# Step order of the final attention unit (the `LAST` schedule): softmax, transposes, probability-value products and dense jobs interleaved anew

A Trainium2 kernel in raw Bass, reviewed for correctness before it was run.

## The reference

~~~python
import numpy as np
import jax
import jax.numpy as jnp
def _softmax(x, axis=-1):
    return jax.nn.softmax(x, axis=axis)
def _gelu(x):
    return jax.nn.gelu(x, approximate=True)
def _silu(x):
    return jax.nn.silu(x)
def _sigmoid(x):
    return jax.nn.sigmoid(x)
def _layernorm(x, axis=-1, eps=1e-05):
    m = jnp.mean(x, axis=axis, keepdims=True)
    v = jnp.var(x, axis=axis, keepdims=True)
    return (x - m) / jnp.sqrt(v + eps)
def _scatter_add(tgt, idx, src, axis=0):
    return tgt.at[idx].add(src)
def _segment_sum(src, seg, n):
    return jax.ops.segment_sum(src, seg, n)
kernel_name = 'mk_lm_tower_d1_tok_ids4096_r4_5703ee'
def setup_inputs(seed: int=0):
    np.random.seed(seed)
    _w = jnp.asarray
    def _rec_inputs():
        import jax
        import jax.numpy as jnp
        _rk = jax.random.key(seed)
        x = jax.random.randint(jax.random.fold_in(_rk, 1), (4, 512), 0, 50399, jnp.int32)
        return x
    x = _rec_inputs()
    def _L0_tok_setup():
        import jax, jax.numpy as jnp
        import numpy as np
        SHARDS = 8
        VOCAB = 12600
        VS = VOCAB // SHARDS
        D = 1024
        SEQ = 512
        B = 4
        key = jax.random.key(seed)
        k1, k2, k3 = jax.random.split(key, 3)
        x = jax.random.randint(k1, (B, SEQ), 0, VOCAB, dtype=jnp.int32)
        kernel = jax.random.normal(k2, (SHARDS, VS, D), jnp.float32) * (1.0 / np.sqrt(VOCAB))
        bias = jnp.zeros((D,), jnp.float32)
        pos_emb = jax.random.normal(k3, (SEQ, D), jnp.float32) * 0.02
        return {'x': x, 'kernel': kernel, 'bias': bias, 'pos_emb': pos_emb}
    _L0_tok_all = _L0_tok_setup()
    _L0_tok_in = {k: v for k, v in _L0_tok_all.items() if k in ('kernel', 'bias', 'pos_emb')}
    del _L0_tok_all
    def _L0_attn_setup():
        import jax, jax.numpy as jnp
        import numpy as np
        B, S, EMB = (2, 512, 1024)
        NHEADS, KVHEADS, HEAD_D = (32, 8, 128)
        SPLITS = (NHEADS * HEAD_D, KVHEADS * HEAD_D, KVHEADS * HEAD_D)
        key = jax.random.key(seed)
        k1, k2, k3 = jax.random.split(key, 3)
        q = jax.random.normal(k1, (B, S, EMB), dtype=jnp.float32)
        w_qkv = jax.random.normal(k2, (sum(SPLITS), EMB), dtype=jnp.float32) * 0.02
        w_dense = jax.random.normal(k3, (EMB, NHEADS * HEAD_D), dtype=jnp.float32) * 0.02
        return {'q': q, 'w_qkv': w_qkv, 'w_dense': w_dense}
    _L0_attn_all = _L0_attn_setup()
    _L0_attn_in = {k: v for k, v in _L0_attn_all.items() if k in ('w_qkv', 'w_dense')}
    del _L0_attn_all
    def _L0_ffn_setup():
        import jax, jax.numpy as jnp
        import numpy as np
        B, L, H, Dh, M = (4, 512, 16, 64, 256)
        D = H * Dh
        key = jax.random.key(seed)
        kx, ku, kd, kp = jax.random.split(key, 4)
        x = jax.random.normal(kx, (B, L, D), dtype=jnp.float32)
        up = jax.random.normal(ku, (H, Dh, M), dtype=jnp.float32)
        down = jax.random.normal(kd, (H, M, Dh), dtype=jnp.float32)
        perm = jax.random.permutation(kp, D)
        return {'x': x, 'up': up, 'down': down, 'perm': perm}
    _L0_ffn_all = _L0_ffn_setup()
    _L0_ffn_in = {k: v for k, v in _L0_ffn_all.items() if k in ('up', 'down', 'perm')}
    del _L0_ffn_all
    return {'x': x, 'L0_tok_kernel': _L0_tok_in['kernel'], 'L0_tok_bias': _L0_tok_in['bias'], 'L0_tok_pos_emb': _L0_tok_in['pos_emb'], 'L0_attn_w_qkv': _L0_attn_in['w_qkv'], 'L0_attn_w_dense': _L0_attn_in['w_dense'], 'L0_ffn_up': _L0_ffn_in['up'], 'L0_ffn_down': _L0_ffn_in['down'], 'L0_ffn_perm': _L0_ffn_in['perm']}
def reference(x, L0_tok_kernel, L0_tok_bias, L0_tok_pos_emb, L0_attn_w_qkv, L0_attn_w_dense, L0_ffn_up, L0_ffn_down, L0_ffn_perm):
    import jax
    import jax.numpy as jnp
    def _L0_tok_ref(x, kernel, bias, pos_emb):
        import jax, jax.numpy as jnp
        import numpy as np
        SHARDS = 8
        VOCAB = 12600
        VS = VOCAB // SHARDS
        D = 1024
        SEQ = 512
        B = 4
        shards, vs, d = kernel.shape
        starts = jnp.arange(shards, dtype=x.dtype) * vs
        def step(acc, shard):
            start, W = shard
            idx = jnp.clip(x - start, 0, vs - 1)
            return (acc + W[idx], None)
        acc0 = jnp.zeros(x.shape + (d,), kernel.dtype)
        out, _ = jax.lax.scan(step, acc0, (starts, kernel))
        out = out + shards * bias + pos_emb
        return out
    def _L0_attn_ref(q, w_qkv, w_dense):
        import jax, jax.numpy as jnp
        import numpy as np
        B, S, EMB = (2, 512, 1024)
        NHEADS, KVHEADS, HEAD_D = (32, 8, 128)
        SPLITS = (NHEADS * HEAD_D, KVHEADS * HEAD_D, KVHEADS * HEAD_D)
        Bq, Sq, _ = q.shape
        qkv = q @ w_qkv.T
        qs, ks, vs = jnp.split(qkv, np.cumsum(SPLITS)[:-1], axis=-1)
        G = NHEADS // KVHEADS
        qh = qs.reshape(Bq, Sq, KVHEADS, G, HEAD_D)
        kh = ks.reshape(Bq, Sq, KVHEADS, HEAD_D)
        vh = vs.reshape(Bq, Sq, KVHEADS, HEAD_D)
        scale = 1.0 / jnp.sqrt(jnp.float32(HEAD_D))
        scores = jnp.einsum('bskgd,btkd->bkgst', qh, kh) * scale
        causal = jnp.tril(jnp.ones((Sq, Sq), dtype=bool))
        scores = jnp.where(causal, scores, jnp.finfo(scores.dtype).min)
        probs = jax.nn.softmax(scores, axis=-1)
        attn = jnp.einsum('bkgst,btkd->bskgd', probs, vh)
        attn = attn.reshape(Bq, Sq, NHEADS * HEAD_D)
        return attn @ w_dense.T
    def _L0_ffn_ref(x, up, down, perm):
        import jax, jax.numpy as jnp
        import numpy as np
        B, L, H, Dh, M = (4, 512, 16, 64, 256)
        D = H * Dh
        b, l, Dm = x.shape
        h, d = (up.shape[0], up.shape[1])
        unperm = jnp.argsort(perm)
        t = x.reshape(b * l, Dm)
        t = t[:, perm]
        t = t.reshape(b * l, h, d)
        t = jnp.einsum('bhd,hdm->bhm', t, up)
        t = jax.nn.gelu(t, approximate=False)
        t = jnp.einsum('bhm,hmd->bhd', t, down)
        t = t.reshape(b * l, h * d)
        t = t[:, unperm]
        out = t.reshape(b, l, Dm)
        return out
    h = _L0_tok_ref(x, L0_tok_kernel, L0_tok_bias, L0_tok_pos_emb)
    h = h + _L0_attn_ref(_layernorm(h, axis=-1), L0_attn_w_qkv, L0_attn_w_dense)
    h = h + _L0_ffn_ref(_layernorm(h, axis=-1), L0_ffn_up, L0_ffn_down, L0_ffn_perm)
    return h
_drawn_inputs = setup_inputs
def setup_inputs(seed=0):
    import zlib
    import numpy as np
    out = dict(_drawn_inputs(seed))
    spreads = {'L0_tok_bias': (0.0, 0.1)}
    factors = {'L0_tok_pos_emb': 3.367}
    for name, (base, spread) in spreads.items():
        noise = np.random.default_rng([zlib.crc32(name.encode()), seed]).standard_normal(out[name].shape)
        drawn = base * np.exp(spread * noise) if base else spread * noise
        out[name] = jnp.asarray(drawn.astype(out[name].dtype))
    for name, factor in factors.items():
        out[name] = (out[name] * factor).astype(out[name].dtype)
    return out
~~~

## The kernel before

This version failed with a data race:

~~~text
RaceCondition: Single-core race (core 0)
READ(pt_hi) without proper synchronization with prior op WRITE(pt_hi) which is Activation instruction #2391, but this READ is only synchronized with Activation instructions through #2390.
Prior Instruction I-22782 : ACT Activation wait:S[tpb_full]>=159 out=[dt.float32r@pt_hi_set+512:[[2304, 128], [1, 384]]] in=[dt.float32@tp_set+512:[[1024, 128], [1, 384]], 0, 1, 0] func=ActivationFunctionType.Copy 
Current Instruction I-17317 :  PE Matmult out=[dt.float32@pv_set+128:[[512, 128], [1, 384]]] in=[dt.float32r@pt_hi_set+512:[[2304, 128], [1, 384]], dt.float32r@v_hi_set+128:[[512, 128], [1, 128]]] start_tensor_calc=False stop_tensor_calc=False tile_size=(128, 128) tile_position=(0, 0) 
~~~

Parts that the change does not touch are left out, as marked.

~~~python
from collections import namedtuple
from contextlib import ExitStack
import concourse.bass as bass
from concourse import mybir
F32 = mybir.dt.float32
F32R = mybir.dt.float32r
BF16 = mybir.dt.bfloat16
I32 = mybir.dt.int32
U32 = mybir.dt.uint32
ALU = mybir.AluOpType
ACT = mybir.ActivationFunctionType
P = 128
B, S, E = 4, 512, 1024
G, HQ, D = 8, 4, 128
KT = E // P
TT = S // P
SHARDS, VS = 8, 1575
VOCAB = SHARDS * VS
HEADS, DH, MH = 16, 64, 256
PAIRS = HEADS // 2
EDGE = 2 * (SHARDS - 1) + 1
SCALE = float(D) ** -0.5
EPS = 1e-5
LOWEST = -3.0e38
RAW, RW = 4, 11
P_OFF = [0, 128, 384, 768]
P_LEN = 1280
SC_AT = [(0, 0), (0, 256), (1, 0), (2, 0)]
PT_OFF = [0, 512, 896]
PT_LEN = 1152
Step = namedtuple("Step", "kind b g i")
FIRST = ("S0 N0 Q2 H0 H1 Ta0 H2 Tb0 S1 Q3 H3 N1 H4 H5 Ta1 H6 Tb1 S2 H7 Q0 N2 PV0 Ta2 Tb2 S3 PV1 K N3 Q1 Ta3 "
         "PV2 Tb3 V PV3 VT")
MID = ("S0 N0 Q2 D0 Ta0 D1 Tb0 S1 N1 Q3 D2 Ta1 D3 Tb1 S2 D4 D5 N2 D6 D7 PV0 Ta2 Q0 Tb2 S3 PV1 K N3 Q1 Ta3 "
       "PV2 Tb3 V PV3 VT")
STATS = ("S0 N0 Q2 D0 Ta0 D1 Tb0 S1 N1 Q3 D2 Ta1 D3 Tb1 S2 D4 D5 N2 D6 D7 Z0 PV0 Z1 Ta2 Z2 Q0 Z3 Tb2 S3 Z4 PV1 K "
         "Z5 N3 Q1 Z6 Ta3 Z7 PV2 Tb3 V PV3 VT")
MLP0 = ("S0 N0 Q2 Y0 H0 Ta0 Y1 H1 Tb0 f S1 H2 N1 Q3 H3 D0 Ta1 H4 D1 Tb1 H5 S2 p F H6 D2 N2 H7 D3 r D4 D5 D6 D7 u0 PV0 "
        "u1 Ta2 u2 Q0 u3 Tb2 S3 P PV1 o N3 K R Ta3 U0 PV2 U1 Tb3 U2 Q1 U3 V PV3 VT")
MLP = ("S0 N0 Q2 q D0 Ta0 f D1 Tb0 S1 N1 Q3 D2 Ta1 D3 Tb1 S2 p F D4 D5 N2 D6 r D7 u0 PV0 u1 "
       "Ta2 u2 Q0 u3 Tb2 S3 P PV1 o N3 K R Ta3 U0 PV2 U1 Tb3 U2 Q1 U3 V PV3 VT")
GATHER = ("S0 N0 Q2 q A D0 Ta0 D1 Tb0 S1 N1 Q3 G0 D2 Ta1 D3 Tb1 S2 G1 D4 D5 N2 D6 G2 D7 PV0 Ta2 Q0 Tb2 S3 PV1 G3 K N3 Q1 "
          "Ta3 PV2 Tb3 V PV3 VT")
EMBED = ("S0 N0 Q2 D0 B0 Ta0 D1 B1 Tb0 S1 N1 Q3 D2 B2 Ta1 D3 B3 Tb1 S2 D4 D5 N2 D6 D7 B4 PV0 B5 Ta2 Q0 B6 Tb2 S3 B7 "
         "PV1 K N3 Q1 Ta3 PV2 Tb3 V PV3 VT")
TURN = ("S0 N0 Q2 D0 Ta0 La D1 Tb0 S1 N1 Lb Q3 X0 Ta1 D2 X1 Tb1 S2 D3 D4 N2 X2 D5 X3 D6 X4 D7 X5 PV0 X6 Ta2 X7 Tb2 S3 "
        "PV1 Q0 N3 K Q1 Ta3 PV2 Tb3 V PV3 VT")
LAST = ("S0 N0 Q2 D0 Ta0 D1 Tb0 S1 N1 Q3 W D2 Ta1 D3 Tb1 S2 D4 N2 D5 D6 Ta2 D7 Tb2 S3 PV0 PV1 N3 PV2 Ta3 Tb3 PV3")
START = "A G0 G1 G2 G3 B0 B1 B2 B3 B4 B5 B6 B7 La Lb X0 X1 X2 X3 X4 X5 X6 X7 Q0 K Q1 V VT"
REST = "D0 D1 D2 D3 D4 Z0 Z1 D5 Z2 Z3 D6 D7 Z4 Z5 Z6 Z7 Y0 Y1"
def unit(order, b, g):
    n = 8 * b + g
    out = []
    for t in order.split():
        kind = t.rstrip("0123456789")
        i = int(t[len(kind):] or 0)
        pair = 2 * (g - 1)
        if kind in ("S", "N", "Ta", "Tb", "PV") or t in ("Q2", "Q3"):
            out.append(Step(kind, b, g, i))
        elif kind in ("Q", "K", "V", "VT"):
            out.append(Step(kind, (n + 1) // 8, (n + 1) % 8, i))
        elif kind == "D":
            out.append(Step(kind, (n - 1) // 8, (n - 1) % 8, i))
        elif kind == "H":
            out.append(Step(kind, b, 0, i))
        elif kind in ("A", "G", "B", "La", "Lb", "X"):
            out.append(Step(kind, b + 1, 0, i))
        elif kind in ("Z", "Y"):
            out.append(Step(kind, b - 1, 0, i))
        elif kind == "W":
            out.append(Step(kind, b, 0, 0))
        elif kind in ("f", "p", "r", "o"):
            out.append(Step(kind.upper(), b - 1, 0, pair))
        elif kind in ("F", "P", "R"):
            out.append(Step(kind, b - 1, 0, pair + 1))
        elif kind == "q":
            if pair > 0 and b > 0:
                out.append(Step("O", b - 1, 0, pair - 1))
        elif kind == "u":
            out.append(Step("U", b - 1, 0, 4 * pair + i))
        elif kind == "U":
            out.append(Step("U", b - 1, 0, 4 * (pair + 1) + i))
    return out
def schedule():
    steps = unit(START, -1, 7)
    for b in range(B):
        steps += unit(STATS if b else FIRST, b, 0)
        for g in range(1, 5):
            steps += unit((MLP0 if g == 1 else MLP) if b else MID, b, g)
        if b + 1 < B:
            steps += unit(GATHER, b, 5) + unit(EMBED, b, 6) + unit(TURN, b, 7)
        else:
            steps += [s for s in unit(GATHER, b, 5) if s.kind not in ("A", "G")] + unit(MID, b, 6) + unit(LAST, b, 7)
    steps += unit(REST, B, 0)
    end = lambda kind, i: [Step("end " + kind, B - 1, 0, i)]
    for p in range(PAIRS):
        steps += end("F", p)
    for p in range(PAIRS):
        steps += end("P", p) + end("U", 4 * p) + end("U", 4 * p + 1)
        if p > 0:
            steps += end("O", p - 1)
        steps += end("U", 4 * p + 2) + end("U", 4 * p + 3)
    return steps + end("O", PAIRS - 1)
STEPS = schedule()
JOBS = ("Q", "K", "V", "D", "H", "Z", "Y", "B", "X", "U", "O", "end U", "end O")
class Tally:
    def __init__(self):
        jobs = [s for s in STEPS if s.kind in JOBS]
        self.at = {s: n for n, s in enumerate(STEPS)}
        self.job = {s: n for n, s in enumerate(jobs)}
        self.qk = {s: n for n, s in enumerate(s for s in jobs if s.kind in ("Q", "K"))}
        self.tiles, self.tile, user = [], {}, []
        for s in jobs:
            if s.kind in ("Q", "K", "V"):
                which = {"Q": s.i, "K": HQ, "V": HQ + 1}[s.kind]
                own = [("qkv", 2 * ((HQ + 2) * s.g + which) + half) for half in range(2)]
            elif s.kind == "D":
                own = [("dense", 8 * s.g + s.i)]
            elif s.kind == "U" and s.i % 4 == 0:
                own = [("up", s.i // 4)]
            elif s.kind == "U":
                self.tile[s] = self.tile[Step("U", s.b, 0, s.i - s.i % 4)]
                user[self.tile[s]] = s
                own = []
            elif s.kind == "O":
                own = [("down", s.i)]
            else:
                own = []
            if own:
                self.tile[s] = len(self.tiles)
            self.tiles += own
            user += [s] * len(own)
        self.user, self.splits, place = user, {s: [] for s in STEPS}, 0
        for m in range(RW, len(self.tiles)):
            place = max(place, self.at[user[m - RW]])
            self.splits[STEPS[place]].append(m)
def tower_kernel(nc, x_cols, x_row, table, bias, pos, edge_cols, w_qkv, w_dense, w_up, w_down, perm_cols, out):
    scratch = nc.dram_tensor("h1_rows", [E, S], F32).ap()
    weights = {"qkv": w_qkv, "dense": w_dense, "up": w_up, "down": w_down}
    tally = Tally()
    job, splits, tiles = tally.job, tally.splits, tally.tiles
    NT = len(tiles)
    def bank(s):
        return job[s] % 2
    def full(s):
        return job[s] + 1
    def before(s):
        return job[s] // 2
    def head(s):
        return 4 * (8 * s.b + s.g) + s.i
    def turn_a(s):
        return 9 * (8 * s.b + s.g) + {"VT": 0, "Ta": 1 + 2 * s.i, "Tb": 2 + 2 * s.i}[s.kind]
    def turn_b(s):
        return 5 * (8 * s.b + s.g) + {"VT": 0, "Ta": 1 + s.i}[s.kind]
    ctx = ExitStack()
    with ctx:
        def sb(name, shape, dt, at=ctx):
            return at.enter_context(nc.sbuf_tensor(name, shape, dt))
        def ps(name, shape, dt=F32):
            return ctx.enter_context(nc.psum_tensor(name, shape, dt))
        def sem(name):
            return ctx.enter_context(nc.semaphore(name))
        with ExitStack() as own:
            xn_hi = sb("xn_hi", [P, KT, S], F32R, own)
            xn_lo = sb("xn_lo", [P, KT, S], F32R, own)
        end_up = sb("end_up", [P, PAIRS, S], F32)
        end_down = sb("end_down", [P, PAIRS, S], F32)
        hacc = sb("hacc", [P, KT, S], F32)
        w_raw = sb("w_raw", [P, RAW, S], F32)
        with ExitStack() as own:
            w_hi = sb("w_hi", [P, RW, S], F32R, own)
            w_lo = sb("w_lo", [P, RW, S], F32R, own)
        end_y = sb("end_y", [P, RW, S], F32)
        end_g = sb("end_g", [P, RW, S], F32)
        q_hi = sb("q_hi", [P, 2, S], F32R)
        q_lo = sb("q_lo", [P, 2, S], F32R)
        k_hi = sb("k_hi", [P, S], F32R)
        k_lo = sb("k_lo", [P, S], F32R)
        v_hi = sb("v_hi", [P, TT, D], F32R)
        v_lo = sb("v_lo", [P, TT, D], F32R)
        at_hi = sb("at_hi", [P, HQ, S], F32R)
        at_lo = sb("at_lo", [P, HQ, S], F32R)
        pt_hi = sb("pt_hi", [P, 2, PT_LEN], F32R)
        pt_lo = sb("pt_lo", [P, 2, PT_LEN], F32R)
        pt3_hi = sb("pt3_hi", [P, 2, 256], F32R)
        pt3_lo = sb("pt3_lo", [P, 2, 256], F32R)
        prob = sb("prob", [P, P_LEN], F32)
        v_feat = prob[:, 0:S]
        y_hi = sb("y_hi", [P, S], F32R)
        y_lo = sb("y_lo", [P, S], F32R)
        y_raw = sb("y_raw", [P, S], F32)
        mean2 = sb("mean2", [P, S], F32)
        rstd2 = sb("rstd2", [P, S], F32)
        hp = sb("hp", [P, 2, S], F32)
        mask = sb("mask", [P, S], F32)
        ident = sb("ident", [P, P], F32)
        ones = sb("ones", [P, P], F32)
        edges = sb("edges", [96, E], BF16)
        coef = sb("coef", [96, B * S], BF16)
        edge_consts = sb("edge_consts", [96, 3], F32)
        xi = sb("xi", [P, B * TT], I32)
        rows = sb("rows", [P, B * TT], I32)
        perm = sb("perm", [P, KT], I32)
        perm_out = sb("perm_out", [P, B, KT], I32)
        stats = sb("stats", [P, TT, 2, 6], F32)
        moments = sb("moments", [P, TT, 2], F32)
        var_eps = sb("var_eps", [P, TT], F32)
        inv_var = sb("inv_var", [P, TT], F32)
        rstd = sb("rstd", [P, TT], F32)
        shift = sb("shift", [P, TT], F32)
        stats2 = sb("stats2", [P, TT, 2, 6], F32)
        moments2 = sb("moments2", [P, TT, 2], F32)
        var_eps2 = sb("var_eps2", [P, TT], F32)
        inv_var2 = sb("inv_var2", [P, TT], F32)
        root2 = sb("root2", [P, TT], F32)
        row_max = sb("row_max", [P, TT], F32)
        neg_max = sb("neg_max", [P, TT], F32)
        row_sum = sb("row_sum", [P, TT], F32)
        inv_sum = sb("inv_sum", [P, TT], F32)
        with ExitStack() as own:
            h_tok = sb("h_tok", [P, TT, E], F32, own)
            row_buf = sb("row_buf", [P, E], F32, own)
        with ExitStack() as own:
            g_hi = sb("g_hi", [P, 4, S], F32R, own)
            g_lo = sb("g_lo", [P, 4, S], F32R, own)
            g_raw = sb("g_raw", [P, 2, S], F32, own)
        end_rows = h_tok[:, :, :].rearrange("p c (h n) -> p (c h) n", h=2)
        sc = ps("sc", [P, 3, S])
        tp = ps("tp", [P, 2, S])
        pv = ps("pv", [P, S])
        fb = ps("fb", [P, 2, S])
        const_in = sem("const_in")
        edge_in = sem("edge_in")
        edge_step = sem("edge_step")
        rows_ready = sem("rows_ready")
        zeroed = sem("zeroed")
        selected = sem("selected")
        pos_in = sem("pos_in")
        gathered = sem("gathered")
        h_step = sem("h_step")
        rstd_done = sem("rstd_done")
        row_ready = sem("row_ready")
        job_full = sem("job_full")
        bank_free = [sem("bank0_free"), sem("bank1_free")]
        split_hi = sem("split_hi")
        w_in = [sem(f"w_in{k}") for k in range(RAW)]
        w_rounded = sem("w_rounded")
        w_ready = sem("w_ready")
# ... lines 249 to 833 left out
def kernel(x, L0_tok_kernel, L0_tok_bias, L0_tok_pos_emb, L0_attn_w_qkv, L0_attn_w_dense,
# ... lines 835 to 873 left out
    args = [nc.dram_tensor(f"in_{name}", a.shape, mybir.dt.from_np(a.dtype), kind="ExternalInput").ap()
            for name, a in arrays.items()]
    out = nc.dram_tensor("out_rows", [B * E, S], F32, kind="ExternalOutput").ap()
# ... lines 877 to 881 left out
~~~

## The change

The final unit (batch 3, group 7) is rescheduled so that each `PV` product runs before a later head's transposes reuse its slot of `pt_hi` and `pt_lo`. `PV0` moves ahead of `Ta2`; `PV1` was already ahead of `Ta3`. The dense jobs `D3` to `D7` of the preceding unit are spread among the later steps, so the PE has work while softmax of heads 2 and 3 runs. The job list, the weight-tile order and every other unit stay as they were.

~~~diff
--- before.py
+++ after.py
@@ -44,9 +44,10 @@
 EMBED = ("S0 N0 Q2 D0 B0 Ta0 D1 B1 Tb0 S1 N1 Q3 D2 B2 Ta1 D3 B3 Tb1 S2 D4 D5 N2 D6 D7 B4 PV0 B5 Ta2 Q0 B6 Tb2 S3 B7 "
          "PV1 K N3 Q1 Ta3 PV2 Tb3 V PV3 VT")
 TURN = ("S0 N0 Q2 D0 Ta0 La D1 Tb0 S1 N1 Lb Q3 X0 Ta1 D2 X1 Tb1 S2 D3 D4 N2 X2 D5 X3 D6 X4 D7 X5 PV0 X6 Ta2 X7 Tb2 S3 "
         "PV1 Q0 N3 K Q1 Ta3 PV2 Tb3 V PV3 VT")
-LAST = ("S0 N0 Q2 D0 Ta0 D1 Tb0 S1 N1 Q3 W D2 Ta1 D3 Tb1 S2 D4 N2 D5 D6 Ta2 D7 Tb2 S3 PV0 PV1 N3 PV2 Ta3 Tb3 PV3")
+LAST = ("S0 N0 Q2 D0 Ta0 D1 Tb0 S1 N1 Q3 W D2 Ta1 PV0 Tb1 S2 D3 D4 N2 PV1 D5 Ta2 Tb2 S3 D6 D7 N3 PV2 Ta3 Tb3 "
+        "PV3")
 START = "A G0 G1 G2 G3 B0 B1 B2 B3 B4 B5 B6 B7 La Lb X0 X1 X2 X3 X4 X5 X6 X7 Q0 K Q1 V VT"
 REST = "D0 D1 D2 D3 D4 Z0 Z1 D5 Z2 Z3 D6 D7 Z4 Z5 Z6 Z7 Y0 Y1"
 def unit(order, b, g):
     n = 8 * b + g
~~~

## The check

The check is the build for the chip, then a run in the instruction-level simulator with its race detector on. The run must end, and the outputs must be finite and agree with the reference within bounds. The ways it can end:

A. it passes
B. a data race: two accesses to the same memory (SBUF, PSUM or DRAM) that nothing orders, a PSUM bank conflict among them
C. a semaphore race: a wait that different increments can meet, or an increment or clear that is not ordered with a wait and can change what the wait sees
D. deadlock or hang: instructions wait on each other for ever, whether the build finds the cycle, the simulator stops, or the run times out
E. NaN or inf turns up in an output or on the way
F. wrong values: finite, but they differ from the reference by more than the check allows
G. a read of memory that was never written or still holds another tile's data, or an access out of bounds
H. the build refuses the kernel: no space, an operand or instruction that the hardware rules do not allow, or a check of the builder such as low-precision accumulation
I. the chip stops the program with an error

## The review, before the run

Lines 249 to 833, which hold the engine programs, are not shown. The ordering rules must be inferred from the allocations, the helpers, the other schedules and the earlier race message.

**What the old race shows.** `turn_b` gives 5*31 + 1 + 2 = 158 for `Ta2` of the last unit. The ACT copy waiting on `tpb_full >= 159` is therefore the `Ta2` copy into slot 0. Old `LAST` ran `Ta2` before `PV0`, and both use slot 0. That copy had nothing ordering it against `PV0`. In the other units the protection is PE program order: `PV0` precedes `Ta2`, and matmuls complete in order. The hidden code appears to lean on step order for buffer reuse.

**`pt_hi`, `pt_lo`, `pt3` (two slots).** The new order has `PV0` before `Ta2`/`Tb2` and `PV1` before `Ta3`/`Tb3`. `Tb0` precedes `PV0`, and `Tb1` precedes `PV1`. The reported race is closed.

**`prob`, `sc`, `tp`.** The order S, N, Ta, Tb per head is unchanged. `S2` still follows `Tb1`, and `N2` follows `S2`. `PV0` between `Ta1` and `Tb1` touches neither `tp` bank. Safe.

**Jobs and weights.** Within `LAST` the job order stays Q2, D0, D1, Q3, D2 to D7. Values of `job`, `bank`, `full` and `before` are unchanged, and so is the tile order. Only the positions of some splits in `STEPS` can move. Safe.

**`pv` (one bank).** `PV1` must wait until the result of `PV0` has been taken out of `pv`. That is normal in every unit.

**`at_hi`, `at_lo`: the place that deserves the least trust.** They are declared `[P, HQ, S]`, one copy for four heads, with no second slot. `PV0` of unit (3,7) is evacuated into head 0 of that copy.

The `D` steps in `LAST` belong to the previous unit: `Step(kind, (n - 1) // 8, (n - 1) % 8, i)` is (3,6). Each D job owns one `[128, 512]` weight tile, `("dense", 8 * s.g + s.i)`, and one `fb` bank. Eight jobs match the eight feature tiles of `hacc`. So one job is one 128-feature output contracted over all four heads, and every `D_i` reads head 0 of `at`.

Every earlier schedule with D jobs puts `D7` before `PV0`: MID `D6 D7 PV0`, GATHER `G2 D7 PV0`, MLP `D7 u0 PV0`, and old LAST `D7 Tb2 S3 PV0`. New `LAST` has `Ta1 PV0 Tb1 S2 D3 D4 N2 PV1 D5 ... D6 D7`. Five dense jobs of unit (3,6) now follow `PV0` of unit (3,7).

If the evacuation waits only for its PV product, it writes `at_hi[:, 0]` as soon as `PV0` ends. `D3` and `D4` read the same bytes after `Tb1` and `S2`.

Nothing visible orders those reads after the write:
- `Tb1` needs the `Ta1` copies, which come earlier.
- `S2` needs `sc` released by the softmax in `S1`, which comes earlier.
- `D3` and `D4` need `fb` banks freed from `Q3` and `D2`, which come earlier.
- Readiness of unit (3,6)'s heads was met long before.

The first PE wait on that evacuation is `PV1`, after `D4`. So `D3` or `D4` against the `at_hi` or `at_lo` write is an unordered pair. `D5` to `D7` would be ordered but would read the new unit's head 0, giving wrong values as well.

If the hidden evacuation instead waits for `full(D7)`, a cycle forms. `PV1` waits for `pv`, the evacuation waits for `D7`, and `D7` sits behind `PV1` in the PE stream. That is a deadlock. The style seen with `pt_hi` makes the missing wait likelier.

**Shapes, dtypes, space, numerics.** Only a string changes. The build should accept it, and no new memory is read unwritten.

Passing would need a second `at` copy or D jobs that use only some heads. The declarations contradict both.

A 5%, B 74%, C 2%, D 12%, E 0.5%, F 5%, G 1%, H 0.3%, I 0.2%.

Forecast: B

## The result

The version failed with a data race.

~~~text
RaceCondition: Single-core race (core 0)
WRITE(at_hi) without proper synchronization with prior op READ(at_hi) which is PE instruction #12905, but this WRITE is only synchronized with PE instructions through #12888.
Prior Instruction I-17231 :  PE Matmult out=[dt.float32@fb_set+512:[[1024, 128], [1, 512]]] in=[dt.float32r@at_hi_set:[[2048, 128], [1, 512]], dt.float32r@w_lo_set+2048:[[5632, 128], [1, 128]]] start_tensor_calc=False stop_tensor_calc=False tile_size=(128, 128) tile_position=(0, 0) 
Current Instruction I-22767 : ACT Activation wait:S[pv_full]>=125 out=[dt.float32r@at_hi_set:[[2048, 128], [1, 512]]] in=[dt.float32@pv_set:[[512, 128], [1, 512]], 0, 1, 0] func=ActivationFunctionType.Copy  update:S[at_rounded]++1
~~~

## The repair

A later version passed the same check. Against the failing version:

~~~diff
--- before.py
+++ after.py
@@ -39,20 +39,19 @@
         "u1 Ta2 u2 Q0 u3 Tb2 S3 P PV1 o N3 K R Ta3 U0 PV2 U1 Tb3 U2 Q1 U3 V PV3 VT")
 MLP = ("S0 N0 Q2 q D0 Ta0 f D1 Tb0 S1 N1 Q3 D2 Ta1 D3 Tb1 S2 p F D4 D5 N2 D6 r D7 u0 PV0 u1 "
        "Ta2 u2 Q0 u3 Tb2 S3 P PV1 o N3 K R Ta3 U0 PV2 U1 Tb3 U2 Q1 U3 V PV3 VT")
 GATHER = ("S0 N0 Q2 q A D0 Ta0 D1 Tb0 S1 N1 Q3 G0 D2 Ta1 D3 Tb1 S2 G1 D4 D5 N2 D6 G2 D7 PV0 Ta2 Q0 Tb2 S3 PV1 G3 K N3 Q1 "
           "Ta3 PV2 Tb3 V PV3 VT")
 EMBED = ("S0 N0 Q2 D0 B0 Ta0 D1 B1 Tb0 S1 N1 Q3 D2 B2 Ta1 D3 B3 Tb1 S2 D4 D5 N2 D6 D7 B4 PV0 B5 Ta2 Q0 B6 Tb2 S3 B7 "
          "PV1 K N3 Q1 Ta3 PV2 Tb3 V PV3 VT")
 TURN = ("S0 N0 Q2 D0 Ta0 La D1 Tb0 S1 N1 Lb Q3 X0 Ta1 D2 X1 Tb1 S2 D3 D4 N2 X2 D5 X3 D6 X4 D7 X5 PV0 X6 Ta2 X7 Tb2 S3 "
         "PV1 Q0 N3 K Q1 Ta3 PV2 Tb3 V PV3 VT")
-LAST = ("S0 N0 Q2 D0 Ta0 D1 Tb0 S1 N1 Q3 W D2 Ta1 PV0 Tb1 S2 D3 D4 N2 PV1 D5 Ta2 Tb2 S3 D6 D7 N3 PV2 Ta3 Tb3 "
-        "PV3")
+LAST = ("S0 N0 Q2 D0 Ta0 D1 Tb0 S1 N1 Q3 W D2 D3 Ta1 D4 Tb1 S2 D5 D6 N2 D7 PV0 Ta2 Tb2 S3 PV1 PV2 N3 Ta3 Tb3 PV3")
 START = "A G0 G1 G2 G3 B0 B1 B2 B3 B4 B5 B6 B7 La Lb X0 X1 X2 X3 X4 X5 X6 X7 Q0 K Q1 V VT"
 REST = "D0 D1 D2 D3 D4 Z0 Z1 D5 Z2 Z3 D6 D7 Z4 Z5 Z6 Z7 Y0 Y1"
 def unit(order, b, g):
     n = 8 * b + g
     out = []
     for t in order.split():
         kind = t.rstrip("0123456789")
         i = int(t[len(kind):] or 0)
         pair = 2 * (g - 1)
~~~

## Why

**The fault.** `LAST` moves `PV0` and `PV1` of unit (3,7) ahead of dense jobs that belong to unit (3,6): `Ta1 PV0 Tb1 S2 D3 D4 N2 PV1 D5 Ta2 Tb2 S3 D6 D7`. `unit()` gives every D step to the previous unit with `Step(kind, (n - 1) // 8, (n - 1) % 8, i)`. Those jobs read the attention result of (3,6). `at_hi = sb("at_hi", [P, HQ, S], F32R)` has one copy per head, and the heads of (3,7) are written over it.

**The writer in the message.** `head(s)` is 4 * 31 + 0 = 124 for `PV0` of unit (3,7), so `S[pv_full]>=125` marks that product as done. The ACT copy writes `at_hi_set:[[2048, 128], [1, 512]]`, which is head 0.

**The reader.** It can be counted from the schedule.
- Jobs before `LAST`: 20 in `START`, 128 for batch 0, 186 each for batches 1 and 2, and 156 for batch 3 through its unit 6. That is 676.
- Within `LAST`: Q2 is 676, D0 677, D1 678, Q3 679, D2 680, D3 681. `job[s] % 2` gives bank 1 for D3, which matches `fb_set+512`.
- Weight tiles before D3: 384 for Q, K and V, 243 dense, 24 up, 24 down, which makes 675. 675 mod 11 is 4, and 4 * 512 matches `w_lo_set+2048`.

So the read is D3 of unit (3,6), multiplying head 0 of `at_hi` with the low part of its weights.

**The order of events.** In the PE stream D3 stands after `PV0`, `Tb1` and `S2`. The ACT copy waits for `pv_full`, which covers PE work only through #12888. D3's read is #12905. Nothing makes the copy wait for it. In the simulated run the read came first, so the tool reports the write.

In the version before, `D7` preceded `PV0`. The same wait on `pv_full` then covered all dense reads, but `Ta2` preceded `PV0`, which gave the `pt_hi` race. The change cured one reuse and opened another.

**The repair.** The deciding part is `D5 D6 N2 D7 PV0 Ta2 Tb2 S3 PV1 PV2 N3 Ta3 Tb3 PV3`. All of D0 to D7 now precede `PV0` in the PE stream. The Trainium skill's page "TensorE: Matmul & The Clock Gate" states that matmuls start and complete in program order. The existing wait for `PV0` therefore implies that D7 has finished reading every head. `PV1`, whose copy overwrites head 1, also follows D7.

`PV0` still precedes `Ta2` and `PV1` still precedes `Ta3`, so the `pt_hi` race stays closed. This is a cure: the reads come before the overwrite, and the wait already in place covers them.

For this fault, the exact spread of D3 to D6 among `Ta1`, `Tb1`, `S2` and `N2` matters only in that they come before `PV0`. Moving `PV2` ahead of `N3` has nothing to do with this fault, since `PV2` already followed D7 and preceded `Ta3`.

**Not settled.** The engine programs are left out, so the writer of `at_lo` and its wait are not seen. The head 1 write after `PV1` against D5 to D7 was not reached by the tool; the order of steps suggests the same fault there.

## On a chip

Yes: the Trainium skill's page "Trainium Architecture — The Big Picture" says engines run in parallel and are ordered only by semaphores, so the ACT copy can overwrite head 0 before D3 or D4 reads it, and the dense output would mix two units without an error. D5 to D7 follow `PV1`, which has to wait for the single `pv` bank, so they would probably read the new head 0 every time; this rests on the step order and the one `pv` bank, as the wait itself is not among the printed lines. No chip run is shown.

## The review in hindsight

The review was right in letter and mechanism. The deciding step was to read D as work of the previous unit, see that `at_hi` has four heads and no second slot, and compare the place of `D7` against `PV0` with that in the other schedules: "Five dense jobs of unit (3,6) now follow `PV0` of unit (3,7)." It then listed what could order `D3` after the copy and found nothing. The wait on `pv_full` in the message confirms its condition "If the evacuation waits only for its PV product".

Two small gaps remain. It described the pair with the write landing first; the tool caught the other direction, with D3's read first and the ACT write unordered behind it. It also followed only head 0, though `PV1 D5 Ta2 Tb2 S3 D6 D7` exposes head 1 in the same way. Neither changes the forecast.

## What to carry to other kernels

When a hand-written step order protects buffers by engine program order, moving a producer earlier to free one buffer can bring its output ahead of the last readers of another. For each moved step, list every buffer that its result overwrites and check that the previous round's last read stands before it and that the wait made by the overwriting instruction covers that read. Compare the new order with the sibling schedules: a relation that holds in every one that has both steps, such as `D7` before `PV0`, may be the only thing that a semaphore wait relies on.
